# A change to a kernel

A Trainium2 kernel in raw Bass. Each change is traced through the code before it is run; then its result is given, and at the end why.

## The inputs

From the reference program:

~~~python
kernel_name = 'mk_cond_seq_d2_seqx_r8_58cd03'
~~~

The reference program's inputs, by name, type and shape:

~~~text
x: float32 [2, 512, 128]
cond_1024: float32 [2, 128]
L0_cond_ln1_g: float32 [128]
L0_cond_ln1_b: float32 [128]
L0_cond_ln2_g: float32 [128]
L0_cond_ln2_b: float32 [128]
L0_cond_ada_w: float32 [128, 768]
L0_cond_ada_b: float32 [768]
L0_cond_grid_wq: float32 [128, 128]
L0_cond_grid_wk: float32 [128, 128]
L0_cond_grid_wv: float32 [128, 128]
L0_cond_grid_wo: float32 [128, 128]
L0_cond_reg_wq: float32 [128, 128]
L0_cond_reg_wk: float32 [128, 128]
L0_cond_reg_wv: float32 [128, 128]
L0_cond_reg_wo: float32 [128, 128]
L0_cond_ent_wq: float32 [128, 128]
L0_cond_ent_wk: float32 [128, 128]
L0_cond_ent_wv: float32 [128, 128]
L0_cond_ent_wo: float32 [128, 128]
L0_cond_sem_wq: float32 [128, 128]
L0_cond_sem_wk: float32 [128, 128]
L0_cond_sem_wv: float32 [128, 128]
L0_cond_sem_wo: float32 [128, 128]
L0_cond_fus_wg: float32 [512, 4]
L0_cond_fus_bg: float32 [4]
L0_cond_fus_wo: float32 [128, 128]
L0_cond_ffn_w1: float32 [128, 512]
L0_cond_ffn_w2: float32 [512, 128]
L0_cond_ffn_w3: float32 [128, 512]
L1_cond_norm_g: float32 [128]
L1_cond_norm_b: float32 [128]
L1_cond_Wq: float32 [128, 128]
L1_cond_bq: float32 [128]
L1_cond_Wk: float32 [128, 128]
L1_cond_bk: float32 [128]
L1_cond_Wv: float32 [128, 128]
L1_cond_bv: float32 [128]
L1_cond_emb_W: float32 [128, 256]
L1_cond_emb_b: float32 [256]
L1_cond_sn_g: float32 [128]
L1_cond_sn_b: float32 [128]
L1_cond_out_W: float32 [128, 128]
L1_cond_out_b: float32 [128]
~~~

## The kernel

This version passes the check below. Parts that the changes do not touch are left out, as marked.

~~~python
from contextlib import ExitStack
import concourse.bass as bass
from concourse import mybir
F32 = mybir.dt.float32
BF16 = mybir.dt.bfloat16
ALU = mybir.AluOpType
ACT = mybir.ActivationFunctionType
AX = mybir.AxisListType
P = 128
B, S, D = 2, 512, 128
T = B * S
NT = T // P
QT = S // P
H, DH = 16, 8
G = 4
NG = H // G
F = 512
FT = F // P
# ... lines 19 to 41 stand in the diff
            return ctx.enter_context(nc.sbuf_tensor(name, shape, dt))
        def sem(name):
            return ctx.enter_context(nc.semaphore(name))
        qk_dram = [[nc.dram_tensor(f"qk_{t}{s}", [B * NG, G, DH, TERMS, S], BF16).ap() for s in "kq"] for t in "gs"]
        x_sb = sb("x_sb", [P, NT, D])
        pa = sb("pa", [P, A_END])
# ... lines 48 to 55 stand in the diff
        vb = sb("vb", [P, 4, QT, G, VW])
        prod = sb("prod", [P, 5 * NT * D])
        parts_mem = sb("parts", [P, 4, 3, B, S], BF16)
        kv = sb("kv", [P, 5, 2, NT, D])
        ql = sb("ql", [P, 2, NT, D])
        o_sb = sb("o_sb", [P, 2, QT, B * NG + 1, G * DH])
# ... lines 62 to 68 stand in the diff
        bst = sb("bst", [P, NT, 6])
        rstd = sb("rstd", [P, 4, NT])
# ... lines 71 to 77 left out
        ls = sb("ls", [P, 5 * NT * H])
        lsm = sb("lsm", [P, 2, NT * H])
        wop = sb("wop", [P, B, 4, D + 4])
        a_buf = parts_mem[:, :, :, :, :].rearrange("p a b c d -> p (a b c d)")[:, 0:8192].bitcast(F32) \
# ... lines 82 to 85 left out
        pv = prod[:, :].rearrange("p (n t d) -> p n t d", n=5, t=NT)
        o_loc = pv[:, 1:4:2]
        woT_sb = oev[:, :].rearrange("p (i c) -> p i c", i=4)
# ... lines 89 to 95 stand in the diff
        th = kvf[:, 4096:5120].rearrange("p (n s) -> p n s", n=2)
        hv = kvf[:, 5120:6144].rearrange("p (n s) -> p n s", n=2)
# ... lines 98 to 116 left out
        OUT_BANKS = ((0, 1, 7), (2, 3, 4), (0, 1, 6), (0, 1, 7))
        OW = D + 4
        LAST = ((0, 1, 7), (2, 3, 4))
        ps = ctx.enter_context(nc.psum_tensor("ps", [P, 8, 512], F32))
        def bank(i):
            return ps[:, i, :]
        names = """warm_in warmed x0_in x1_in pa_in wqk_in wb_in wo_in wc_in rw_in cst_in grid0_out sem0_out
# ... lines 124 to 129 left out
          var3 rstd3 xh3_ready xT3 nx3 qv_mm k_mm q_max qv_ready q_exp k_max k_exp kt_mm kt_sb ctx_mm ctx_sb qT qT_sb
          yl_mm var4 rstd4 xh4_ready xT4 h4 h4_tanh u4 z_mm o_ready gb_ready""".split()
# ... lines 132 to 138 stand in the diff
                count[0] += 1
                ins.then_inc(s, 1)
                eng.wait_ge(s, count[0])
# ... lines 142 to 145 left out
        def _(sp):
            xs = x.rearrange("b (t p) d -> b p t d", p=P)
            sp.dma_start(x_sb[:, 0:QT, :], xs[0]).then_inc(sm["x0_in"], 16)
            sp.dma_start(pa[:, :], pk_a).then_inc(sm["pa_in"], 16)
            sp.dma_start(x_sb[:, QT:NT, :], xs[1]).then_inc(sm["x1_in"], 16)
            sp.dma_start(wb[:, 0:512], pk_b[:, 0:512]).then_inc(sm["wqk_in"], 16)
# ... lines 152 to 159 stand in the diff
            def parts_out(i):
                b, n = i // 4, i % 4
                ty, side = n // 2, n % 2
                dst = qk_dram[ty][side].rearrange("(b g) h d j q -> b (g h d) j q", b=B)[b]
                runs = ((5, 1, 0), (3, 2, 0), (0, 3, 0)) if side else ((0, 3, 0), (3, 2, 1), (5, 1, 2))
                for k, (j0, c, first) in enumerate(runs):
                    sp.wait_ge(sm[f"part{k + 1}"], i + 1)
                    src = parts_mem[:, n, first:first + (c if side else 1), b, :]
                    sp.dma_start(dst[:, j0:j0 + c, :], src if side else src.broadcast_to([P, c, S])) \
# ... lines 169 to 183 stand in the diff
                    far = P - 1 - edge
                    end = (NT - 1) * (edge > 0)
                    for dst, src in ((kv[to:to + BULK, slot], kv[at:at + BULK, 1]),
                                     (kv[to + BULK:to + P - 1, slot], kv[at + BULK:at + P - 1, 1]),
                                     (kv[edge:edge + 1, slot, :, tile_to:tile_to + NT - 1],
                                      kv[far:far + 1, 1, :, tile_at:tile_at + NT - 1]),
                                     (kv[edge:edge + 1, slot, :, end], kv[edge:edge + 1, 1, :, end])):
# ... lines 191 to 197 stand in the diff
            sp.wait_ge(qk_out[1][0], OUTS)
            load(1, 0)
            for i in range(4, 8):
# ... lines 201 to 221 stand in the diff
                sp.dma_start(dst[:, pair], x_sb[:, 2 * pair:2 * pair + 2, :]).then_inc(sm["out_done"], 16)
            sp.wait_ge(sm["out_done"], 16 * (NT // 2))
        @block.gpsimd
        def _(gp):
            link = chainer(gp, sm["gp_chain"])
            link(gp.memset(mhalf[:, :], -0.5))
            def inv_std(k, eps, t0, t1, var, ready):
                gp.wait_ge(*var)
                link(gp.tensor_scalar(rstd[:, k, t0:t1], mv[:, k, t0:t1, 1], eps, None, ALU.add))
                gp.tensor_tensor(rstd[:, k, t0:t1], rstd[:, k, t0:t1], mhalf[:, t0:t1], ALU.pow).then_inc(ready, 1)
            for b in range(B):
                inv_std(0, 1e-6, QT * b, QT * (b + 1), (sm["var1"], b + 1), sm["rstd1"])
            gp.memset(vb[:, :, :, :, :], 1.0).then_inc(sm["ones_set"], 1)
            gp.wait_ge(sm["nx_ready"], 2)
# ... lines 236 to 249 stand in the diff
                ins = gp.tensor_tensor(pv[:, n], kv[:, n, 0], ql[:, 0 if n < 3 else 1], ALU.mult)
            link(ins)
            pg = prod[:, :].rearrange("p (g d) -> p g d", d=DH)
            link(gp.tensor_tensor(pg[:, :, 0:4], pg[:, :, 0:4], pg[:, :, 4:8], ALU.add))
            link(gp.tensor_tensor(pg[:, :, 0:2], pg[:, :, 0:2], pg[:, :, 2:4], ALU.add))
# ... lines 255 to 284 stand in the diff
            link(gp.tensor_tensor(cgb, cond, rw[:, R_OB:R_OB + P].unsqueeze(1).broadcast_to([P, B, D]), ALU.mult))
            for b in range(B):
                inv_std(1, 1e-6, QT * b, QT * (b + 1), (sm["var2"], b + 1), sm["rstd2"])
            for b in range(B):
                inv_std(2, 1e-5, QT * b, QT * (b + 1), (sm["var3"], b + 1), sm["rstd3"])
                t = slice(QT * b, QT * (b + 1))
                gp.wait_ge(sm["x2_done"], b + 1)
# ... lines 292 to 295 left out
        def max_evac(act, step, par):
            act.wait_ge(sm["mt_ready"], step + 1)
            act.activation(mrow[:, par, :], bank(7)[0:3 * G, 0:S // 2].bitcast(BF16), ACT.Copy).then_inc(sm["mt_evac"], 1)
        @block.scalar
        def _(act):
            link = chainer(act, sm["act_chain"])
            act.sem_inc(sm["st_free"], 2)
# ... lines 303 to 320 left out
            for t in range(NT):
                act.wait_ge(sm["tok_mm"], t + 1)
                bk = bank(2 + t % 4)
# ... lines 324 to 332 left out
            for j in range(NT, 3 * NT):
                act.wait_ge(sm["tok_mm"], j + 1)
                src = bank(2 + j % 4)
                if j < 2 * NT:
                    dst = kv[:, 1:4:2, :, j - NT, :]
                    act.activation(dst, src.rearrange("p (n a d) -> p n a d", n=2, a=2), ACT.Copy).then_inc(sm["tok_act"], 1)
# ... lines 339 to 341 left out
                if j == 15:
                    max_evac(act, 0, 0)
            def o_evac(n):
# ... lines 345 to 377 stand in the diff
                act.activation(nT[:, b, :], bank((5, 0)[b]), ACT.Identity, scale=ga[:, 1, b:b + 1],
# ... lines 379 to 393 left out
            def q_exp(b):
                act.wait_ge(sm["q_max"], b + 1)
                qb = q_sb[:, QT * b:QT * (b + 1), :]
                act.activation(qb, qb, ACT.Exp).then_inc(sm["q_exp"], 1)
# ... lines 398 to 444 left out
        def _(dve):
            link = chainer(dve, sm["dve_chain"])
# ... lines 447 to 461 left out
            dve.tensor_copy(silb[:, :, :], sil[:, 2, :].unsqueeze(2).broadcast_to([P, B, P])).then_inc(sm["silb_ready"], 1)
# ... lines 463 to 475 left out
            dve.tensor_tensor(ba[:, :, :], ba[:, :, :], ada[:, 3:6, :], ALU.add).then_inc(sm["ga_ready"], 1)
# ... lines 477 to 480 left out
            dve.tensor_scalar(gr[:, :, D:2 * D], gr[:, :, D:2 * D], 0.5, None, ALU.mult).then_inc(sm["gr_ready"], 1)
            for i in range(9):
                if i < 8:
# ... lines 484 to 487 left out
                    dve.scalar_tensor_tensor(resid[i % 3], bank(4 + n), SCALE if n % 2 else 1.0, parts_mem[:, n, 0, b, :],
                                             ALU.mult, ALU.subtract).then_inc(sm["resid1"], 1)
                if i >= 1:
                    b, n = (i - 1) // 4, (i - 1) % 4
                    dve.wait_ge(sm["resid1"], i)
# ... lines 493 to 519 stand in the diff
                dve.reciprocal(orec[:, :].unsqueeze(2), t7[:, :, DH:DH + 1]).then_inc(sm["o_rec"], 1)
# ... lines 521 to 527 stand in the diff
                i, n, bk = ((0, 3, 6), (3, 1, 7))[k // 3]
                src = bank(bk)[:, 0:n * (D + 4)].rearrange("p (i c) -> p i c", i=n)
# ... lines 530 to 538 left out
                if k == 5:
                    ins.then_inc(sm["fold_sb"], 1)
                    dve.wait_ge(sm["fold_sb"], 1)
# ... lines 542 to 576 stand in the diff
                dve.wait_ge(sm["p_mm"], 2 * (k + 1))
# ... lines 578 to 586 left out
            def x1_pair(k):
                g = gate[:, k]
                dve.wait_ge(sm["gate_exp"], k + 1)
# ... lines 590 to 592 left out
                for m in range(8):
# ... lines 594 to 597 left out
                    src = bank(OUT_BANKS[k][j])[:, OW * i:OW * i + D] if i < 3 else \
# ... lines 599 to 608 left out
            def xhat(k, b, src, var, inv, ready):
                dve.wait_ge(inv, b + 1)
                dve.wait_ge(var, b + 1)
                for t in range(QT):
                    normalise(k, QT * b + t, xh[:, QT * b + t, :], src[:, t, :]).then_inc(ready, 1)
# ... lines 614 to 619 left out
            def stats2(b):
                dve.wait_ge(sm["x1_step"], 16 * (b + 1))
# ... lines 622 to 634 stand in the diff
                dve.scalar_tensor_tensor(hv[:, n % 2], th[:, n % 2], 1.0, bank(2 + 2 * (n % 2)), ALU.add, ALU.mult) \
# ... lines 636 to 638 left out
                dve.tensor_tensor(u_sb[:, f, b, :], hv[:, n % 2], bank(3 + 2 * (n % 2)), ALU.mult).then_inc(sm["u_ready"], 1)
            def x2(b):
# ... lines 641 to 644 left out
                dve.tensor_tensor(tiles(b), tiles(b), hb, ALU.add).then_inc(sm["x2_done"], 1)
# ... lines 646 to 649 left out
            def k_max(b):
# ... lines 651 to 654 left out
                dve.tensor_tensor(k[:, 2:3], pa[:, C_BK:C_BK + 1], k[:, 1:2], ALU.subtract).then_inc(sm["k_max"], 1)
# ... lines 656 to 748 left out
        def _(pe):
            pe.sem_inc(sm["ot_ready"], 1)
            pe.sem_inc(sm["a_free"], 2)
# ... lines 752 to 778 left out
            def token_product(j, halves=(0, 1)):
                dst = bank(2 + j % 4)
# ... lines 781 to 791 left out
                side, c = (nxb, 512 * (1 + j // NT)) if j < 2 * NT else (nxs, 1280)
# ... lines 793 to 816 left out
            def fold():
                pe.wait_ge(sm["woT_sb"], 1)
                for i in range(4):
                    dst = bank(6 + i // 3)[:, (D + 4) * (i % 3):(D + 4) * (i % 3 + 1)]
                    pe.matmul(dst[:, 0:D], woT_sb[:, i, :], wc[:, W_FWO:W_FWO + D], start=True, stop=True)
# ... lines 822 to 849 stand in the diff
                    ins = pe.matmul(bank(6)[VW * h:VW * (h + 1), q], vb[:, u, kt, h, :],
                                    a_buf[:, kt % 2, h, q], start=kt == 0 and half == 0, stop=kt == QT - 1 and half == 1)
# ... lines 852 to 869 stand in the diff
            pe.wait_ge(sm["gr_ready"], 1)
# ... lines 871 to 877 stand in the diff
                    if step == 0 and r == 7:
# ... lines 879 to 889 stand in the diff
                    pe.wait_ge(sm["loc_out"], 1)
                    pe.wait_ge(sm["s_max"], 16 * STEPS)
                elif t == QT:
                    pe.wait_ge(sm["o_norm"], STEPS + 1)
                elif t not in (1, QT + 1):
                    pe.wait_ge(sm["oT_sb"], t - 1)
                def tile(ty):
                    first = b * NG + 1
                    return o_sb[:, ty, q, first:first + NG, :].rearrange("p g c -> p (g c)")
                srcs = [tile(0), o_loc[:, 0, t, :], o_loc[:, 1, t, :], tile(1)]
                for i, src in enumerate(srcs):
                    ins = pe.transpose(bank((t % 2, 5 + t % 2 * 2)[b])[:, P * i:P * (i + 1)], src, ident)
                ins.then_inc(sm["oT"], 1)
            def out_product(t):
                k, j = t // 2, t % 2
                pe.wait_ge(sm["oT_sb"], (QT, QT, NT, NT)[k])
                if k == 0:
                    pe.wait_ge(sm["o_norm"], STEPS)
                elif k >= 2:
                    pe.wait_ge(sm["x1_step"], 8 if k == 2 else 24)
                    pe.wait_ge(sm["o_evac"], STEPS + 1)
                for i in range(4):
                    bk, c = (OUT_BANKS[k][j], OW * i) if i < 3 else (OUT_BANKS[k][2], OW * j)
# ... lines 913 to 960 stand in the diff
                if n >= 2:
# ... lines 962 to 1017 left out
            def xT2(b):
                pe.wait_ge(sm["oT_sb"], NT)
# ... lines 1020 to 1022 left out
            def xT4(b):
# ... lines 1024 to 1030 stand in the diff
            pe.wait_ge(sm["x1_step"], 8)
            pe.wait_ge(sm["o_evac"], STEPS + 1)
# ... lines 1033 to 1037 left out
            pe.wait_ge(sm["oT_sb"], NT)
# ... lines 1039 to 1087 left out
def _constants():
    import numpy as np
# ... lines 1090 to 1097 stand in the diff
        kside[3 * t + 1] = -s * at
        kside[3 * t + 2] = s
# ... lines 1100 to 1115 stand in the diff
        if t % QT == 0:
# ... lines 1117 to 1124 stand in the diff
    from concourse.bass_utils import run_bass_kernel_spmd as run
# ... lines 1126 to 1132 stand in the diff
    cond = a["cond_1024"]
    cols = np.stack([l0["ln1_g"], l0["ln2_g"], l1["sn_g"], l0["ln1_b"], l0["ln2_b"], l1["sn_b"], l1["norm_g"], l1["norm_b"],
                     l1["bk"], cond[0], cond[1], block(ab, 1), block(ab, 4), block(eb, 0), block(ab, 0), block(ab, 3),
                     block(eb, 1)], 1)
    pk_a = np.concatenate([cols, block(aw, 1), block(aw, 4), block(ew, 0), block(aw, 0), block(aw, 3), block(ew, 1),
                           block(aw, 2), block(aw, 5), eye, hmask, lmask], 1)
    pk_b = np.concatenate([l0["grid_wk"], l0["grid_wq"], l0["sem_wk"], l0["sem_wq"],
# ... lines 1140 to 1142 left out
    w2 = l0["ffn_w2"].reshape(FT, P, D).transpose(1, 0, 2).reshape(P, FT * D)
    pk_c = np.concatenate([l0["grid_wo"], l0["reg_wo"], l0["ent_wo"], l0["sem_wo"], l0["fus_wo"], fwg,
# ... lines 1145 to 1151 stand in the diff
    args.append(nc.dram_tensor("out", (B, S, D), F32, kind="ExternalOutput").ap())
    program(nc, *args)
    r = run(nc, [arrays], core_ids=[0])
    return r.results[0]["out"]
~~~

## The check

Each version is built for the chip and then run in the instruction-level simulator with its race detector on. The run must end, and the outputs must be finite and agree with the reference within bounds. A version can fail by a data race, a semaphore race, a deadlock, NaN or inf, wrong values, a read of memory that it has not written, or a refusal by the build. The simulator fills memory that was never written with NaN and refuses most reads of bytes that still belong to an earlier tile.

## Change 1, to the kernel above

~~~diff
--- before.py
+++ after.py
@@ -19,23 +19,27 @@
 SCALE = 1.0 / DH ** 0.5
 TERMS = 6
 DATA = TERMS * DH
-MROW = 64
+HALF = P // 2
+BIAS = 3 * QT
+MROW = DATA + BIAS
+PARTS = 3
+CROWS = HALF - DATA
 OUTS = 16 * 2 * 3
-LOADS = 16 * (2 + 1)
-ROWS = MROW + 3 * G
+LOADS = 16 * 2 * 2
 STEPS = 2 * B * NG
 VW = 32
 WARM = 20
-LOOPED = STEPS // 4 - 1
 T_AT = (5, 7, 9, 11)
-O_AT = (6, 7)
+O_AT = (10, 11)
 BULK = 112
+HEADS = (1, 0, 3, 2)
+LOC_SOFT = 3
 C_GAIN, C_BIAS, C_NG, C_NB, C_BK, C_COND, C_ADA, C_END = 0, 3, 6, 7, 8, 9, 11, 17
 A_W, A_GW, A_ID, A_HM, A_LM, A_END = (C_END + n for n in (0, 768, 1024, 1152, 1280, 1304))
 R_G, R_BQ, R_BV, R_OB, R_COND, R_FB, R_END = 0, 256, 384, 512, 640, 896, 900
 W_WO, W_FWO, W_FWG, W_W1, W_W3, W_W2, W_QV, W_K, W_OUT, W_END = (
     0, 512, 640, 656, 1168, 1680, 2192, 2448, 2576, 2704)
-def program(nc, x, pk_a, pk_b, pk_c, rows, cst_bf, stk_c, stk_o, out):
+def program(nc, x, pk_a, pk_b, pk_c, rows, cst_bf, stk_c, out):
     ctx = ExitStack()
     with ctx:
         def sb(name, shape, dt=F32):
@@ -48,8 +52,8 @@
         wb = sb("wb", [P, 1536])
         wc = sb("wc", [P, W_END])
         rw = sb("rw", [P, R_END])
-        cb = sb("cb", [P, 2 * P], BF16)
-        stk = sb("stk", [ROWS, 4, 2, G, S], BF16)
+        cb = sb("cb", [P, 6 * P], BF16)
+        stk = sb("stk", [P, 4, 2, G // 2, S], BF16)
         nxb = sb("nx", [P, B, S])
         nxs = sb("nxs", [P, B, S])
         vc = sb("vc", [P, 2, B * NG, QT, G * DH])
@@ -62,7 +66,7 @@
         oev = sb("oev", [P, S])
         mneg = sb("mneg", [P, 2, G * QT])
         mres = sb("mres", [P, 2, G * QT])
-        mprt = sb("mprt", [P, 2, QT, 3, G], BF16)
+        mprt = sb("mprt", [P, 2, QT, G, PARTS], BF16)
         mrow = sb("mrow", [G * 3, 2, S], BF16)
         orec = sb("orec", [P, QT * G])
         mv = sb("mv", [P, 4, NT, 2])
@@ -89,7 +93,11 @@
         ident = pa[:, A_ID:A_ID + P]
         hmask = pa[:, A_HM:A_HM + P]
         lmask = pa[:, A_LM:A_LM + 3 * NT]
-        ident_b, diag_b = cb[:, 0:P], cb[:, P:2 * P]
+        ident_b = cb[:, 0:P]
+        def ident_h(half, f):
+            return cb[HALF * half:HALF * (half + 1), P * (2 + f):P * (3 + f)]
+        def diag_h(half, f):
+            return cb[HALF * half:HALF * (half + 1), P * (4 + f):P * (5 + f)]
         oT_sb = kvf[:, 0:2048].rearrange("p (n i c) -> p n i c", n=QT, i=4)
         xh = kvf[:, 2048:3072].rearrange("p (t d) -> p t d", t=NT)
         nT = kvf[:, 3072:4096].rearrange("p (b s) -> p b s", b=B)
@@ -132,7 +140,7 @@
         sm = {n: sem(n) for n in names}
         load_done = [sem(f"load_done{u}") for u in range(4)]
         v_done = [sem(f"v_done{u}") for u in range(4)]
-        m_done = [sem(f"m_done{u}") for u in range(4)]
+        m_done = [[sem(f"m_done{u}_{p}") for p in range(2)] for u in range(4)]
         def chainer(eng, s):
             count = [0]
             def link(ins):
@@ -152,8 +160,8 @@
             sp.dma_start(rw[:, :], rows).then_inc(sm["rw_in"], 16)
             sp.dma_start(wb[:, 512:1536], pk_b[:, 512:1536]).then_inc(sm["wb_in"], 16)
             stk_r = stk[:, :, :, :, :].rearrange("r a b c d -> r (a b c d)")
-            sp.dma_start(stk_r[DATA:MROW, :], stk_c).then_inc(sm["cst_in"], 16)
-            sp.dma_start(stk_r[MROW:ROWS, :], stk_o).then_inc(sm["cst_in"], 16)
+            for half in range(2):
+                sp.dma_start(stk_r[HALF * half + DATA:HALF * (half + 1), :], stk_c).then_inc(sm["cst_in"], 16)
             sp.dma_start(cb[:, :], cst_bf).then_inc(sm["cst_in"], 16)
             sp.dma_start(wc[:, 0:W_W1], pk_c[:, 0:W_W1]).then_inc(sm["wo_in"], 16)
             sp.dma_start(wc[:, W_W1:W_END], pk_c[:, W_W1:W_END]).then_inc(sm["wc_in"], 16)
@@ -169,15 +177,17 @@
                         .then_inc(qk_out[ty][b], 16)
             def load(u, bg):
                 for side in range(2):
-                    src = qk_dram[u % 2][side].rearrange("n h d j q -> n (d j) h q")
-                    sp.dma_start(stk[0:DATA, u, side, :, :], src[bass.ds(bg, 1)].rearrange("o r h q -> (o r) h q")) \
-                        .then_inc(load_done[u], 16)
-                sp.dma_start(stk[MROW:ROWS, u, 1, :, :].rearrange("r h q -> r (h q)"), stk_o[:, G * S:2 * G * S]) \
-                    .then_inc(load_done[u], 16)
-            def max_rows(step, u):
+                    src = qk_dram[u % 2][side].rearrange("n (p s) d j q -> n s (d j) p q", s=2)
+                    for half in range(2):
+                        sp.dma_start(stk[HALF * half:HALF * half + DATA, u, side, :, :], src[bg, half]) \
+                            .then_inc(load_done[u], 16)
+            def max_rows(step):
+                u = step % 4
                 sp.wait_ge(sm["mt_evac"], step + 1)
-                sp.dma_start(stk[MROW:ROWS, u, 1, :, :],
-                             mrow[:, u % 2, :].unsqueeze(1).broadcast_to([3 * G, G, S])).then_inc(m_done[u], 16)
+                for h in HEADS:
+                    at = HALF * (h % 2) + MROW
+                    sp.dma_start(stk[at:at + PARTS, u, 1, h // 2, :],
+                                 mrow[PARTS * h:PARTS * (h + 1), u % 2, :]).then_inc(m_done[u][h // 2], 16)
             def neighbours():
                 sp.wait_ge(sm["tok_act"], 3 * NT)
                 for slot, to, at, edge, tile_to, tile_at in ((0, 1, 0, 0, 1, 0), (2, 0, 1, P - 1, 0, 1)):
@@ -191,7 +201,6 @@
                         sp.dma_start(dst, src).then_inc(sm["kv_moved"], 16)
             for i in range(3):
                 parts_out(i)
-            sp.wait_ge(sm["cst_in"], 48)
             sp.wait_ge(qk_out[0][0], OUTS)
             load(0, 0)
             parts_out(3)
@@ -201,21 +210,16 @@
                 parts_out(i)
             for u in range(2, 4):
                 load(u, 1)
-            max_rows(0, 0)
+            max_rows(0)
             neighbours()
             for ty in range(2):
                 sp.wait_ge(qk_out[ty][1], OUTS)
-            def steps(it, last):
-                for u in range(4):
-                    n = 4 * it + u
-                    if not (last and u == 3):
-                        max_rows(n + 1, (u + 1) % 4)
-                    if not last:
-                        sp.wait_ge(sm["a_free"], 2 + 4 * (n + 1))
-                        load(u, 2 * (it + 1) + u // 2)
-            with sp.Fori(0, LOOPED) as it:
-                steps(it, False)
-            steps(LOOPED, True)
+            for n in range(STEPS):
+                if n + 1 < STEPS:
+                    max_rows(n + 1)
+                if n + 4 < STEPS:
+                    sp.wait_ge(sm["a_free"], 2 + 4 * (n + 1))
+                    load(n % 4, (n + 4) // 2)
             for pair in range(NT // 2):
                 sp.wait_ge(sm["o_ready"], pair + 1)
                 dst = out.rearrange("b (n t p) d -> p (b n) t d", n=2, p=P)
@@ -236,14 +240,30 @@
             for par in range(2):
                 gp.tensor_copy(nxs[:, :, par::2], nxb[:, :, 1 - par::2]).then_inc(sm["nxs_ready"], 1)
             l5 = ls[:, :].rearrange("p (n c) -> p n c", n=5)
-            def spread_v(u, bg):
-                gp.tensor_copy(vb[:, u, :, :, 0:DH].rearrange("p k h (o c) -> p o k h c", o=1),
-                               vc[:, u % 2, bass.ds(bg, 1)].rearrange("p o k (h c) -> p o k h c", h=G)) \
-                    .then_inc(v_done[u], 1)
+            def spread_v(n):
+                u, bg = n % 4, n // 2
+                gp.tensor_copy(vb[:, u, :, :, 0:DH].rearrange("p k h c -> p k h c"),
+                               vc[:, u % 2, bg].rearrange("p k (h c) -> p k h c", h=G)).then_inc(v_done[u], 1)
+            def split(step):
+                par = step % 2
+                m = mneg[:, par, :].rearrange("p (q h) -> p q h", h=G)
+                r = mres[:, par, :].rearrange("p (q h) -> p q h", h=G)
+                gp.wait_ge(sm["s_max"], 16 * (step + 1))
+                if step >= 2:
+                    gp.wait_ge(sm["mt_ready"], step - 1)
+                gp.tensor_copy(mprt[:, par, :, :, 0], m).then_inc(sm["split_step"], 1)
+                gp.wait_ge(sm["split_step"], 3 * step + 1)
+                gp.tensor_tensor(r, m, mprt[:, par, :, :, 0], ALU.subtract).then_inc(sm["split_step"], 1)
+                gp.wait_ge(sm["split_step"], 3 * step + 2)
+                gp.tensor_copy(mprt[:, par, :, :, 1], r).then_inc(sm["split_step"], 1)
+                gp.wait_ge(sm["split_step"], 3 * step + 3)
+                gp.tensor_tensor(mprt[:, par, :, :, 2], r, mprt[:, par, :, :, 1], ALU.subtract).then_inc(sm["m_split"], 1)
             gp.wait_ge(sm["ones_set"], 1)
             gp.wait_ge(sm["tok_act"], 2 * NT)
-            for u in range(4):
-                spread_v(u, u // 2)
+            for n in range(4):
+                spread_v(n)
+            split(0)
+            split(1)
             gp.wait_ge(sm["tok_act"], 4 * NT)
             gp.wait_ge(sm["kv_moved"], 16 * 8)
             for n in range(5):
@@ -255,30 +275,43 @@
             link(gp.tensor_tensor(ls[:, :].unsqueeze(2), pg[:, :, 0:1], pg[:, :, 1:2], ALU.add))
             lr = ls[:, 0:3 * NT * H].rearrange("p (n h) -> p n h", h=H)
             gp.tensor_tensor(lr, lr, lmask.unsqueeze(2).broadcast_to([P, 3 * NT, H]), ALU.add).then_inc(sm["loc_scores"], 1)
-            with gp.Fori(0, LOOPED) as it:
-                for u in range(4):
-                    gp.wait_ge(sm["a_free"], 2 + 4 * (4 * it + u + 1))
-                    spread_v(u, 2 * (it + 1) + u // 2)
-            gp.wait_ge(sm["loc_max"], 1)
-            gp.tensor_tensor(l5[:, 0:3, :], l5[:, 0:3, :], lsm[:, 0:1, :].broadcast_to([P, 3, NT * H]), ALU.subtract)
-            gp.tensor_tensor(l5[:, 3:5, :], l5[:, 3:5, :], lsm[:, 1:2, :].broadcast_to([P, 2, NT * H]), ALU.subtract) \
-                .then_inc(sm["loc_soft"], 1)
-            gp.wait_ge(sm["loc_exp"], 1)
-            link(gp.tensor_tensor(lsm[:, :, :], l5[:, 0:4:3, :], l5[:, 1:5:3, :], ALU.add))
-            gp.tensor_tensor(lsm[:, 0, :], lsm[:, 0, :], l5[:, 2, :], ALU.add).then_inc(sm["loc_sum"], 1)
-            for n in range(5):
+            def local_weights(n):
                 w = ls[:, n * NT * H:(n + 1) * NT * H].unsqueeze(2).broadcast_to([P, NT * H, DH])
-                ins = gp.tensor_tensor(pv[:, n].rearrange("p t (h d) -> p (t h) d", d=DH),
-                                       kv[:, n, 1].rearrange("p t (h d) -> p (t h) d", d=DH), w, ALU.mult)
-            link(ins)
-            link(gp.tensor_tensor(pv[:, 0], pv[:, 0], pv[:, 1], ALU.add))
-            gp.tensor_tensor(o_loc[:, 0], pv[:, 0], pv[:, 2], ALU.add)
-            link(gp.tensor_tensor(o_loc[:, 1], pv[:, 3], pv[:, 4], ALU.add))
-            gp.wait_ge(sm["loc_inv"], 4)
-            for a in range(2):
-                o8 = o_loc[:, a].rearrange("p t (h d) -> p (t h) d", d=DH)
-                ins = gp.tensor_tensor(o8, o8, lsm[:, a, :].unsqueeze(2).broadcast_to([P, NT * H, DH]), ALU.mult)
-            ins.then_inc(sm["loc_out"], 1)
+                link(gp.tensor_tensor(pv[:, n].rearrange("p t (h d) -> p (t h) d", d=DH),
+                                      kv[:, n, 1].rearrange("p t (h d) -> p (t h) d", d=DH), w, ALU.mult))
+            def local_part(n):
+                if n == LOC_SOFT:
+                    gp.wait_ge(sm["loc_max"], 1)
+                    gp.tensor_tensor(l5[:, 0:3, :], l5[:, 0:3, :], lsm[:, 0:1, :].broadcast_to([P, 3, NT * H]), ALU.subtract)
+                    gp.tensor_tensor(l5[:, 3:5, :], l5[:, 3:5, :], lsm[:, 1:2, :].broadcast_to([P, 2, NT * H]),
+                                     ALU.subtract).then_inc(sm["loc_soft"], 1)
+                elif n == LOC_SOFT + 2:
+                    gp.wait_ge(sm["loc_exp"], 1)
+                    link(gp.tensor_tensor(lsm[:, :, :], l5[:, 0:4:3, :], l5[:, 1:5:3, :], ALU.add))
+                    gp.tensor_tensor(lsm[:, 0, :], lsm[:, 0, :], l5[:, 2, :], ALU.add).then_inc(sm["loc_sum"], 1)
+                    local_weights(0)
+                elif n == LOC_SOFT + 3:
+                    local_weights(1)
+                    local_weights(2)
+                elif n == LOC_SOFT + 4:
+                    local_weights(3)
+                    local_weights(4)
+                elif n == LOC_SOFT + 5:
+                    link(gp.tensor_tensor(pv[:, 0], pv[:, 0], pv[:, 1], ALU.add))
+                    gp.tensor_tensor(o_loc[:, 0], pv[:, 0], pv[:, 2], ALU.add)
+                    link(gp.tensor_tensor(o_loc[:, 1], pv[:, 3], pv[:, 4], ALU.add))
+                elif n == LOC_SOFT + 6:
+                    gp.wait_ge(sm["loc_inv"], 1)
+                    for a in range(2):
+                        o8 = o_loc[:, a].rearrange("p t (h d) -> p (t h) d", d=DH)
+                        ins = gp.tensor_tensor(o8, o8, lsm[:, a, :].unsqueeze(2).broadcast_to([P, NT * H, DH]), ALU.mult)
+                    ins.then_inc(sm["loc_out"], 1)
+            for n in range(STEPS - 2):
+                if n + 4 < STEPS:
+                    gp.wait_ge(sm["a_free"], 2 + 4 * (n + 1))
+                    spread_v(n + 4)
+                split(n + 2)
+                local_part(n)
             gp.wait_ge(sm["rw_in"], 16)
             cond = rw[:, R_COND:R_COND + 256].rearrange("p (b d) -> p b d", b=B)
             gp.tensor_scalar(cgh, cond, 0.5, None, ALU.mult)
@@ -345,33 +378,30 @@
                 act.wait_ge(sm["a_free"], 4 * n + 2)
                 act.wait_ge(sm["ot_ready"], n + 1)
                 act.activation(oev[:, :], bank(6), ACT.Copy).then_inc(sm["o_evac"], 1)
-            def steps(it, last):
-                for u in range(4):
-                    n = 4 * it + u
-                    for kt in range(QT):
-                        act.wait_ge(sm["a_free"], 4 * n + kt + 1)
-                        for p in range(2):
-                            act.wait_ge(sm["st_ready"], 8 * n + 2 * kt + p + 1)
-                            act.activation(a_buf[:, kt % 2, 2 * p:2 * p + 2, :], ps[:, 2 + 2 * p:4 + 2 * p, :], ACT.Exp) \
-                                .then_inc(sm["st_free"], 1)
-                            if kt == 0 and p == 1:
-                                o_evac(n)
-                            if kt == 2 and p == 1 and not (last and u == 3):
-                                max_evac(act, n + 1, (u + 1) % 2)
-                        if last and u == 0 and kt == 1:
-                            act.wait_ge(sm["loc_soft"], 1)
-                            act.activation(ls[:, :], ls[:, :], ACT.Exp).then_inc(sm["loc_exp"], 1)
-                        if last and u == 3 and kt == 2:
-                            gate_exp(0)
+            def step(n):
+                for kt in range(QT):
+                    act.wait_ge(sm["a_free"], 4 * n + kt + 1)
+                    for p in range(2):
+                        act.wait_ge(sm["st_ready"], 8 * n + 2 * kt + p + 1)
+                        act.activation(a_buf[:, kt % 2, 2 * p:2 * p + 2, :], ps[:, 2 + 2 * p:4 + 2 * p, :], ACT.Exp) \
+                            .then_inc(sm["st_free"], 1)
+                        if kt == 0 and p == 1:
+                            o_evac(n)
+                        if kt == 1 and p == 0 and n + 1 < STEPS:
+                            max_evac(act, n + 1, (n + 1) % 2)
+                    if n == LOC_SOFT + 1 and kt == 0:
+                        act.wait_ge(sm["loc_soft"], 1)
+                        act.activation(ls[:, :], ls[:, :], ACT.Exp).then_inc(sm["loc_exp"], 1)
+                    if n == STEPS - 1 and kt == 3:
+                        gate_exp(0)
             def gate_exp(k):
                 act.wait_ge(sm["logits"], k + 1)
                 act.activation(gate[:, k], gate[:, k], ACT.Exp).then_inc(sm["gate_exp"], 1)
             act.wait_ge(sm["grid1_out"], OUTS)
             act.wait_ge(sm["sem1_out"], OUTS)
             act.wait_ge(sm["primed"], 1)
-            with act.Fori(0, LOOPED) as it:
-                steps(it, False)
-            steps(LOOPED, True)
+            for n in range(STEPS):
+                step(n)
             o_evac(STEPS)
             def nx2(b):
                 act.wait_ge(sm["xT2"], b + 1)
@@ -493,27 +523,12 @@
                     dve.wait_ge(sm["part2"], i)
                     dve.tensor_tensor(parts_mem[:, n, 2, b, :], resid[(i - 1) % 3], parts_mem[:, n, 1, b, :], ALU.subtract) \
                         .then_inc(sm["part3"], 1)
-            def row_max(step, r, par):
+            def row_max(step, r):
+                if r == 0 and step >= 2:
+                    dve.wait_ge(sm["m_split"], step - 1)
                 dve.wait_ge(sm["s_ready"], 16 * step + r + 1)
-                dve.tensor_reduce(mneg[:, par, r:r + 1], bank(r % 2), AX.X, ALU.max, negate=True) \
+                dve.tensor_reduce(mneg[:, step % 2, r:r + 1], bank(r % 2), AX.X, ALU.max, negate=True) \
                     .then_inc(sm["s_max"], 1)
-            def split(step, par, k):
-                m = mneg[:, par, :].rearrange("p (h q) -> p q h", h=G)
-                r = mres[:, par, :].rearrange("p (h q) -> p q h", h=G)
-                if k == 0:
-                    dve.wait_ge(sm["s_max"], 16 * (step + 1))
-                else:
-                    dve.wait_ge(sm["split_step"], 4 * step + k)
-                if k == 0:
-                    dve.tensor_copy(mprt[:, par, :, 0, :], m).then_inc(sm["split_step"], 1)
-                elif k == 1:
-                    dve.tensor_tensor(r, m, mprt[:, par, :, 0, :], ALU.subtract).then_inc(sm["split_step"], 1)
-                elif k == 2:
-                    dve.tensor_copy(mprt[:, par, :, 1, :], r).then_inc(sm["split_step"], 1)
-                elif k == 3:
-                    dve.tensor_tensor(r, r, mprt[:, par, :, 1, :], ALU.subtract).then_inc(sm["split_step"], 1)
-                else:
-                    dve.tensor_copy(mprt[:, par, :, 2, :], r).then_inc(sm["m_split"], 1)
             def o_inv(n):
                 t7 = bank(7).rearrange("p (n c) -> p n c", c=VW)
                 dve.wait_ge(sm["ot_ready"], n + 2)
@@ -521,7 +536,7 @@
             def o_norm(n, ty, slot):
                 t4d = bank(7).rearrange("p (q h c) -> p q h c", q=QT, c=VW)
                 dve.wait_ge(sm["o_rec"], n + 1)
-                dst = o_sb[:, ty, :, bass.ds(slot, 1), :].rearrange("p q o (h d) -> p q (o h) d", d=DH)
+                dst = o_sb[:, ty, :, slot, :].rearrange("p q (h d) -> p q h d", d=DH)
                 inv = orec[:, :].rearrange("p (q h) -> p q h", q=QT).unsqueeze(3).broadcast_to([P, QT, G, DH])
                 dve.tensor_tensor(dst, t4d[:, :, :, 0:DH], inv, ALU.mult).then_inc(sm["o_norm"], 1)
             def fold(k):
@@ -542,35 +557,30 @@
                     dve.memset(bank(6), 1.0).then_inc(sm["primed"], 1)
             for step in range(2):
                 for r in range(4 * G):
-                    row_max(step, r, step)
-                    if step == 1 and r < 5:
-                        split(0, 0, r)
+                    row_max(step, r)
                     if step == 0 and 8 <= r < 14:
                         fold(r - 8)
-            def steps(it, last):
-                for u in range(4):
-                    n = 4 * it + u
-                    ahead = not (last and u >= 2)
-                    for kt in range(QT):
-                        for r in range(4 * kt, 4 * kt + 4):
-                            if ahead:
-                                row_max(n + 2, r, u % 2)
-                            if r < 5 and not (last and u == 3):
-                                split(n + 1, (u + 1) % 2, r)
-                            if r == 4:
-                                o_inv(n)
-                            if r == 5:
-                                o_norm(n, (u + 1) % 2, 2 * it + (u + 1) // 2)
-                            if last and u == 2 and r in T_AT:
-                                t = T_AT.index(r)
-                                dve.wait_ge(sm["oT"], t + 1)
-                                dve.tensor_copy(oT_sb[:, t], bank(t % 2).rearrange("p (i c) -> p i c", i=4)) \
-                                    .then_inc(sm["oT_sb"], 1)
-                            if last and (u, r) in ((0, 11), (0, 15), (1, 3), (1, 7)):
-                                c = NT * H // 4 * (2 * u + (r % 8 == 7 or r == 15))
-                                dve.wait_ge(sm["loc_sum"], 1)
-                                dve.reciprocal(lsm[:, :, c:c + NT * H // 4], lsm[:, :, c:c + NT * H // 4]) \
-                                    .then_inc(sm["loc_inv"], 1)
+            def step_max(n):
+                ahead = n + 2 < STEPS
+                for r in range(4 * G):
+                    if ahead:
+                        row_max(n + 2, r)
+                    if r == 8:
+                        o_inv(n)
+                    if r == 9:
+                        o_norm(n, (n + 1) % 2, (n + 1) // 2)
+                    if n == LOC_SOFT and r == 3:
+                        dve.wait_ge(sm["loc_scores"], 1)
+                        link(dve.tensor_tensor(lsm[:, :, :], l5[:, 0:4:3, :], l5[:, 1:5:3, :], ALU.max))
+                        dve.tensor_tensor(lsm[:, 0, :], lsm[:, 0, :], l5[:, 2, :], ALU.max).then_inc(sm["loc_max"], 1)
+                    if n == LOC_SOFT + 4 and r == 3:
+                        dve.wait_ge(sm["loc_sum"], 1)
+                        dve.reciprocal(lsm[:, :, :], lsm[:, :, :]).then_inc(sm["loc_inv"], 1)
+                    if n == STEPS - 2 and r in T_AT:
+                        t = T_AT.index(r)
+                        dve.wait_ge(sm["oT"], t + 1)
+                        dve.tensor_copy(oT_sb[:, t], bank(t % 2).rearrange("p (i c) -> p i c", i=4)) \
+                            .then_inc(sm["oT_sb"], 1)
             def gate_logits(k):
                 g, g3 = gate[:, k], gate_3[:, k]
                 b0, _, b3 = OUT_BANKS[k]
@@ -622,13 +632,9 @@
                 norm_stats(1, b, tiles(b), sm["var2"], done=2)
             def xh2(b):
                 xhat(1, b, tiles(b), sm["var2"], sm["rstd2"], sm["xh2_ready"])
-            with dve.Fori(0, LOOPED) as it:
-                steps(it, False)
             l5 = ls[:, :].rearrange("p (n c) -> p n c", n=5)
-            dve.wait_ge(sm["loc_scores"], 1)
-            link(dve.tensor_tensor(lsm[:, :, :], l5[:, 0:4:3, :], l5[:, 1:5:3, :], ALU.max))
-            dve.tensor_tensor(lsm[:, 0, :], lsm[:, 0, :], l5[:, 2, :], ALU.max).then_inc(sm["loc_max"], 1)
-            steps(LOOPED, True)
+            for n in range(STEPS):
+                step_max(n)
             def ffn(b, f):
                 n = FT * b + f
                 dve.wait_ge(sm["h_tanh"], n + 1)
@@ -822,28 +828,45 @@
                     ins = pe.matmul(dst[:, D:D + 4], woT_sb[:, i, :], wc[:, W_FWG + 4 * i:W_FWG + 4 * (i + 1)],
                                     start=True, stop=True)
                 ins.then_inc(sm["fold_mm"], 1)
-            def score(u, r, step):
-                h, q = r // QT, r % QT
+            def score(step, r):
+                u, half, q, pair = step % 4, r % 2, r // G, r % G // 2
+                at = HALF * half
                 dst = bank(r % 2)
-                if step is not None:
+                if 16 * step + r >= 2:
                     pe.wait_ge(sm["s_max"], 16 * step + r - 1)
-                ins = pe.matmul(dst, stk[:, u, 1, h, P * q:P * (q + 1)], stk[:, u, 0, h, :], start=True, stop=u % 2 == 1)
-                if u % 2 == 0:
-                    ins = pe.matmul(dst[:, P * q:P * (q + 1)], ident_b, diag_b, start=False, stop=True)
-                ins.then_inc(sm["s_ready"], 1)
-            def score_t(u, kt, h, step):
-                if h % 2 == 0:
-                    pe.wait_ge(sm["st_free"], 8 * step + 2 * kt + h // 2 + 1)
-                dst = bank(2 + h)
-                ins = pe.matmul(dst, stk[:, u, 0, h, P * kt:P * (kt + 1)], stk[:, u, 1, h, :], start=True, stop=u % 2 == 1)
-                if u % 2 == 0:
-                    ins = pe.matmul(dst[:, P * kt:P * (kt + 1)], ident_b, diag_b, start=False, stop=True)
-                if h % 2 == 1:
+                ins = pe.matmul(dst, stk[at:at + MROW, u, 1, pair, P * q:P * (q + 1)], stk[at:at + MROW, u, 0, pair, :],
+                                start=True, stop=u % 2 == 1)
+                if u % 2 == 1:
+                    ins.then_inc(sm["s_ready"], 1)
+            def score_diag(step, r, f):
+                half, q = r % 2, r // G
+                if step % 2 == 0:
+                    ins = pe.matmul(bank(r % 2)[:, P * q:P * (q + 1)], ident_h(half, f), diag_h(half, f),
+                                    start=False, stop=f == 1)
+                    if f == 1:
+                        ins.then_inc(sm["s_ready"], 1)
+            def score_t(step, kt, h):
+                u, half, pair = step % 4, h % 2, h // 2
+                at = HALF * half
+                if half == 1:
+                    pe.wait_ge(sm["st_free"], 8 * step + 2 * kt + pair + 1)
+                ins = pe.matmul(bank(2 + h), stk[at:at + MROW + PARTS, u, 0, pair, P * kt:P * (kt + 1)],
+                                stk[at:at + MROW + PARTS, u, 1, pair, :], start=True, stop=u % 2 == 1)
+                if u % 2 == 1 and half == 0:
                     ins.then_inc(sm["st_ready"], 1)
-            def weighted(u, kt, step, half):
+            def score_t_diag(step, kt, h, f):
+                half = h % 2
+                if step % 2 == 0:
+                    ins = pe.matmul(bank(2 + h)[:, P * kt:P * (kt + 1)], ident_h(half, f), diag_h(half, f),
+                                    start=False, stop=f == 1)
+                    if half == 0 and f == 1:
+                        ins.then_inc(sm["st_ready"], 1)
+            def weighted(step, kt, half):
+                u = step % 4
                 if half == 0:
                     pe.wait_ge(sm["st_free"], 2 + 8 * step + 2 * kt + 2)
                     if kt == 0:
+                        pe.wait_ge(v_done[u], step // 4 + 1)
                         pe.wait_ge(sm["o_evac"], step + 1)
                 q = slice(S // 2 * half, S // 2 * (half + 1))
                 for h in range(G):
@@ -852,18 +875,23 @@
                 if half == 1:
                     ins.then_inc(sm["a_free"], 1)
             def o_back(n):
-                pe.wait_ge(sm["mt_evac"], n + 1)
+                if n + 1 < STEPS:
+                    pe.wait_ge(sm["mt_evac"], n + 2)
+                else:
+                    pe.wait_ge(sm["o_norm"], n)
                 pe.wait_ge(sm["o_evac"], n + 1)
                 for q in range(QT):
                     ins = pe.transpose(bank(7)[:, P * q:P * (q + 1)], oev[:, P * q:P * (q + 1)], ident)
                 ins.then_inc(sm["ot_ready"], 1)
-            def max_t(step, par, normed):
+            def max_t(step):
                 pe.wait_ge(sm["m_split"], step + 1)
-                if normed is not None:
-                    pe.wait_ge(sm["o_norm"], normed)
+                if step >= 2:
+                    pe.wait_ge(sm["o_norm"], step - 1)
+                elif step == 1:
+                    pe.wait_ge(sm["mt_evac"], 1)
                 for q in range(QT):
-                    ins = pe.transpose(bank(7)[0:3 * G, P // 2 * q:P // 2 * (q + 1)].bitcast(BF16),
-                                       mprt[:, par, q].rearrange("p c h -> p (c h)"), ident_b)
+                    ins = pe.transpose(bank(7)[0:PARTS * G, HALF * q:HALF * (q + 1)].bitcast(BF16),
+                                       mprt[:, step % 2, q].rearrange("p h c -> p (h c)"), ident_b)
                 ins.then_inc(sm["mt_ready"], 1)
             pe.wait_ge(sm["cst_in"], 48)
             pe.wait_ge(sm["nxs_ready"], 2)
@@ -871,7 +899,9 @@
             for step in range(2):
                 pe.wait_ge(load_done[step], LOADS)
                 for r in range(4 * G):
-                    score(step, r, step if 16 * step + r >= 2 else None)
+                    score(step, r)
+                    for f in range(2):
+                        score_diag(step, r, f)
                     token_unit(16 * step + r)
                     if step == 0 and r == 3:
                         wo_transposes()
@@ -879,11 +909,14 @@
                         fold()
                     if step == 1 and r == 8:
                         pe.wait_ge(sm["fold_sb"], 1)
-                        max_t(0, 0, None)
-            pe.wait_ge(m_done[0], 16)
+                        max_t(0)
             pe.wait_ge(sm["tok_act"], 4 * NT)
-            for h in range(G):
-                score_t(0, 0, h, 0)
+            for h in HEADS:
+                if h % 2 == 1:
+                    pe.wait_ge(m_done[0][h // 2], 32)
+                score_t(0, 0, h)
+                for f in range(2):
+                    score_t_diag(0, 0, h, f)
             def out_t(t):
                 b, q = t // QT, t % QT
                 if t == 0:
@@ -913,48 +946,43 @@
                     ins = pe.matmul(bank(bk)[:, c:c + OW], oT_sb[:, t % QT, i, :], wop[:, t // QT, i, :],
                                     start=True, stop=True)
                 ins.then_inc(sm["p_mm"], 1)
-            def steps(it, last):
-                for u in range(4):
-                    n = 4 * it + u
-                    ahead = not (last and u >= 2)
-                    w = (u + 2) % 4
-                    for kt in range(QT):
-                        if kt == 0 and ahead:
-                            pe.wait_ge(load_done[w], LOADS * (it + 1 + (u >= 2)))
-                        more = not (last and u == 3 and kt == 3)
-                        if kt == 3 and more:
-                            pe.wait_ge(m_done[(u + 1) % 4], 16 * (it + 1 + (u == 3)))
-                        def st(h):
-                            if more and kt < 3:
-                                score_t(u, kt + 1, h, n)
-                            elif more:
-                                score_t((u + 1) % 4, 0, h, n + 1)
-                        def s(i):
-                            if ahead:
-                                score(w, 4 * kt + i, n + 2)
-                            elif u == 2 and 4 * kt + i in T_AT:
-                                out_t(T_AT.index(4 * kt + i))
-                            elif u == 3 and 4 * kt + i in O_AT:
-                                out_product(O_AT.index(4 * kt + i))
-                        s(0)
-                        st(0)
-                        st(1)
-                        s(1)
-                        if kt == 0:
-                            pe.wait_ge(v_done[u], it + 1)
-                        weighted(u, kt, n, 0)
-                        s(2)
-                        st(2)
-                        st(3)
-                        s(3)
-                        if kt == 1 and not (last and u == 3):
-                            max_t(n + 1, (u + 1) % 2, n + 1)
-                        weighted(u, kt, n, 1)
-                        if kt == 0:
-                            o_back(n)
-            with pe.Fori(0, LOOPED) as it:
-                steps(it, False)
-            steps(LOOPED, True)
+            def score_pair(n, kt, j):
+                s, t = (n + 2, 4 * kt + j), (n, kt + 1, HEADS[j])
+                if kt == QT - 1:
+                    t = (n + 1, 0, HEADS[j])
+                    if n + 1 < STEPS and j % 2 == 0:
+                        pe.wait_ge(m_done[(n + 1) % 4][j // 2], 32 * ((n + 1) // 4 + 1))
+                ahead, more = n + 2 < STEPS, t[0] < STEPS
+                if ahead:
+                    score(*s)
+                if more:
+                    score_t(*t)
+                for f in range(2):
+                    if ahead:
+                        score_diag(*s, f)
+                    if more:
+                        score_t_diag(*t, f)
+                r = 4 * kt + j
+                if n == STEPS - 2 and r in T_AT:
+                    out_t(T_AT.index(r))
+                elif n == STEPS - 1 and r in O_AT:
+                    out_product(O_AT.index(r))
+            def step(n):
+                for kt in range(QT):
+                    if kt == 0 and n + 2 < STEPS:
+                        pe.wait_ge(load_done[(n + 2) % 4], LOADS * ((n + 2) // 4 + 1))
+                    score_pair(n, kt, 0)
+                    score_pair(n, kt, 1)
+                    weighted(n, kt, 0)
+                    score_pair(n, kt, 2)
+                    score_pair(n, kt, 3)
+                    weighted(n, kt, 1)
+                    if kt == 0 and n + 1 < STEPS:
+                        max_t(n + 1)
+                    if kt == 1:
+                        o_back(n)
+            for n in range(STEPS):
+                step(n)
             def h_products(b, f):
                 n = FT * b + f
                 pe.wait_ge(sm["nx2"], b + 1)
@@ -1024,7 +1052,7 @@
                 transposes(LAST[b][0], xh, sm["xT4"], sm["xh4_ready"], QT * b)
             def keep_warm(bk, n):
                 for _ in range(n):
-                    pe.matmul(bank(bk)[:, 0:2 * P], ident_b, cb[:, :], start=True, stop=True)
+                    pe.matmul(bank(bk)[:, 0:2 * P], ident_b, cb[:, 0:2 * P], start=True, stop=True)
             pe.wait_ge(sm["wc_in"], 16)
             for t in range(2, QT):
                 out_product(t)
@@ -1090,8 +1118,8 @@
     bf = mybir.dt.np(BF16)
     tok = np.arange(S)
     tile, at = tok // P, tok % P
-    kside = np.zeros((MROW - DATA, S), np.float32)
-    qside = np.zeros((MROW - DATA, S), np.float32)
+    kside = np.zeros((BIAS, S), np.float32)
+    qside = np.zeros((BIAS, S), np.float32)
     for t in range(QT):
         s = np.sign(tile - t).astype(np.float32)
         kside[3 * t] = -s * P * (tile - t)
@@ -1100,16 +1128,16 @@
         qside[3 * t] = tile == t
         qside[3 * t + 1] = tile == t
         qside[3 * t + 2] = (tile == t) * at
-    stk_c = np.zeros((MROW - DATA, 4, 2, G, S), np.float32)
+    stk_c = np.zeros((CROWS, 4, 2, G // 2, S), np.float32)
     for u in (0, 2):
-        stk_c[:, u, 0] = kside[:, None, :]
-        stk_c[:, u, 1] = qside[:, None, :]
-    stk_o = np.zeros((3, G, 4, 2, G, S), np.float32)
-    for h in range(G):
-        stk_o[:, h, :, 0, h] = 1.0
+        stk_c[:BIAS, u, 0] = kside[:, None, :]
+        stk_c[:BIAS, u, 1] = qside[:, None, :]
+    stk_c[BIAS:BIAS + PARTS, :, 0] = 1.0
     i = np.arange(P)
     diag = -np.abs(i[:, None] - i[None, :]).astype(np.float32)
-    cst_bf = np.concatenate([np.eye(P, dtype=np.float32), diag], 1)
+    eye = np.eye(P, dtype=np.float32)
+    halves = [np.concatenate([m[HALF * f:HALF * (f + 1)]] * 2, 0) for m in (eye, diag) for f in range(2)]
+    cst_bf = np.concatenate([eye, diag] + halves, 1)
     hmask = (i[:, None] // DH == i[None, :] // DH).astype(np.float32)
     lmask = np.zeros((P, 3, NT), np.float32)
     for t in range(NT):
@@ -1117,8 +1145,7 @@
             lmask[0, 0, t] = -1e9
         if t % QT == QT - 1:
             lmask[P - 1, 2, t] = -1e9
-    return (np.eye(P, dtype=np.float32), hmask, lmask.reshape(P, 3 * NT), cst_bf.astype(bf),
-            stk_c.reshape(MROW - DATA, -1).astype(bf), stk_o.reshape(3 * G, -1).astype(bf))
+    return eye, hmask, lmask.reshape(P, 3 * NT), cst_bf.astype(bf), stk_c.reshape(CROWS, -1).astype(bf)
 def kernel(**inputs):
     import numpy as np
     import concourse.bacc as bacc
@@ -1126,7 +1153,7 @@
     a = {k: np.asarray(v) for k, v in inputs.items()}
     l0 = {k[8:]: v for k, v in a.items() if k.startswith("L0_cond_")}
     l1 = {k[8:]: v for k, v in a.items() if k.startswith("L1_cond_")}
-    eye, hmask, lmask, cst_bf, stk_c, stk_o = _constants()
+    eye, hmask, lmask, cst_bf, stk_c = _constants()
     def block(w, j):
         return w[..., P * j:P * (j + 1)]
     aw, ab, ew, eb = l0["ada_w"], l0["ada_b"], l1["emb_W"], l1["emb_b"]
@@ -1145,7 +1172,7 @@
                            l0["ffn_w1"], l0["ffn_w3"], w2, l1["Wq"], l1["Wv"], l1["Wk"], l1["out_W"]], 1)
     row = np.concatenate([block(ab, 2), block(ab, 5), l1["bq"], l1["bv"], l1["out_b"], cond[0], cond[1], l0["fus_bg"]])
     arrays = {"x": a["x"], "pk_a": pk_a, "pk_b": pk_b, "pk_c": pk_c, "rows": np.broadcast_to(row, (P, R_END)),
-              "cst_bf": cst_bf, "stk_c": stk_c, "stk_o": stk_o}
+              "cst_bf": cst_bf, "stk_c": stk_c}
     arrays = {k: np.ascontiguousarray(v) for k, v in arrays.items()}
     nc = bacc.Bacc("TRN2", target_bir_lowering=False, num_devices=1)
     args = [nc.dram_tensor(k, v.shape, mybir.dt.from_np(v.dtype), kind="ExternalInput").ap() for k, v in arrays.items()]
~~~

### Trace

1. Hunks in order.
- Constants: HALF=64, BIAS=12, MROW=60, CROWS=16, LOADS=64, O_AT, HEADS, LOC_SOFT.
- `cb` is 6·P wide, `stk` [P,4,2,2,S], `mprt` ordered (q,h,c), with `ident_h`/`diag_h` added.
- `m_done` becomes 4×2 semaphores.
- SP: constants per half, `load`, `max_rows`, and the `cst_in` wait dropped. Loops are unrolled on all engines.
- GpSimd takes `split` and the spread-out local attention.
- ACT: `max_evac` at kt 1, `gate_exp` at kt 3.
- DVE: `row_max`, `step_max`, a single `loc_inv`.
- PE: 64-row `score`, `score_t`, diagonals, `o_back` at kt 1, `max_t` at kt 0, `score_pair`.
- Host: `stk_c`, `cst_bf`; `stk_o` gone.

2. Layout of `stk`. `load` views heads as `(p s)`, so head h=2p+s goes to half s, pair p. Rows are 0..47 and 64..111; source `src[bg, half]` is 48×2×512, as is the destination. `stk_c` fills rows 48..63 and 112..127, 16 rows × 8192 elements, and 4·2·2·512 is 8192. Max rows sit at 60..62 and 124..126. Every row that `score` (60 rows) and `score_t` (63 rows) read has a writer.

3. Arithmetic. `score` takes `q=r//G` and head r%4, so r=4q+h; `split` reads `"p (q h) -> p q h"`, which matches. `max_t` flattens (h c), so head h fills mrow rows 3h..3h+2, which `mrow[PARTS * h:PARTS * (h + 1)...]` sends out. Side 0 holds 1.0 in rows 60..62, so `score_t` adds −max per query. The diagonals: blocks 2,3 of cb hold eye rows 0..63 and 64..127, each repeated in both halves, and blocks 4,5 the same for diag. The sum over f is eyeᵀ·diag, the whole diagonal.

4. Do the two row tiles meet in a PSUM bank? The PSUM page of the Trainium skill forbids different row tiles in one bank at once. Half 0 scores write bank 0 and half 1 bank 1; `score_t` puts odd heads in 3,5 and even heads in 2,4. Diagonals keep their half's bank. HEADS pairs opposite halves in distinct banks, so they stay apart. In even steps each score's `start=True` is followed in its own bank only by its own two additions.

5. Is st_ready early for the odd head? HEADS issues 1 then 0; the increment is on head 0's last matmul. The TensorE page states that matmuls complete in program order, so head 1 has landed. For u even the increment is on head 0's f=1 diagonal. The st_free wait is on the odd head, issued first: 8·step+2·kt+pair+1, with 2 primed, is exactly the preceding exp of that pair.

6. Loads and max rows. Four DMAs give 64 = LOADS per use. Step n+2 waits 64·((n+2)//4+1): n=0 gives 64, n=2 (u=0) gives 128, n=13 gives 256. `load(n % 4, (n + 4) // 2)` follows a_free 2+4(n+1), after all score_t reads of step n. `m_done[u][pair]` gets 32 per use, full counts only; the waits are 32 for steps 0..3 and 128 for 12..15. Could max_rows(n+1) overwrite rows still read by step n−3? It waits mt_evac n+2, behind max_t(n+1) in PE step n.

7. The removed `sp.wait_ge(sm["cst_in"], 48)`. max_rows(0) writes rows that the constant DMA wrote. It waits mt_evac 1, thus mt_ready, thus PE, whose `pe.wait_ge(sm["cst_in"], 48)` stands before any score. Loads touch other partitions. Ordered.

8. `split` on GpSimd. Each of its four operations waits for the last by split_step 3·step+1..3. Operands are SBUF only, legal for this engine. Rewriting mprt for step waits mt_ready step−1, after max_t(step−2) read it; that also implies m_split of step−2, so `mres` is free. DVE's `row_max` r=0 waits m_split step−1 before reusing mneg. At startup, max_t(0) needs split(0), behind tok_act 16; the kv waits at 3·NT and 4·NT suggest two increments for each of the first eight tokens, but those lines and `token_unit` are left out. As far as printed, no dependence runs back.

9. Bank 7 in a middle trip, n=5. PE ends kt 0 with max_t(6), waiting o_norm 5, that is o_norm(4) done. ACT copies at kt 1, p 0. PE's o_back(5) at the end of kt 1 waits mt_evac 7 and o_evac 6. DVE runs o_inv(5) at r=8 and o_norm(5) at r=9. max_t(7) waits o_norm 6. n=0: max_t(1) waits mt_evac 1. n=15: no max_t, and o_back waits o_norm 15, o_norm(14). Every handover is closed.

10. Is there a cycle? max_t(n+1) needs split(n+1), GpSimd trip n−1, which waits a_free 2+4n, all weighted of step n−1, and s_max of DVE step n−1: both earlier. PE score r=11 needs row_max r=9, after o_inv at r=8, whose ot_ready came at kt 1. ACT's max_evac follows the kt 1, p 0 exp, and weighted kt 0 needs only kt 0 exps plus o_evac(n), which precede it. No cycle.

11. Local attention. DVE step 3 waits loc_scores, made before GpSimd's loop; GpSimd trip 3 gets loc_max and signals loc_soft; ACT exponentiates in step 4; trip 5 waits loc_exp and signals loc_sum; DVE step 7 inverts; trip 9 waits loc_inv 1, one increment only. GpSimd trip 3 needs PE step 3 and DVE step 3, not ACT step 4. Trips 5 to 8 chain by `link`. Unlinked neighbours write slices that the other does not touch.

12. Tail. Step 14: out_t at r=5,7,9,11 uses banks 0,1; the first waits s_max 256, later ones oT_sb. DVE copies in the same order, with o_back(14) issued before out_t(2). Step 15: out_product at r=10,11 waits o_norm 16, met by o_norm(15) at r=9 after o_back(15); bank 7 is then free. gate_exp(0) after kt 3 waits logits from DVE after its loop, which needs p_mm 2; the kt 3 exps are already issued, so the last weighted runs. `l5` is assigned before `step_max` is called.

13. Space: stk falls from 32 KiB to 16 KiB a partition while cb grows 1 KiB. Four more semaphores; the total is not visible but the growth is small.

14. Weighing: no fault followed to an end. The riskiest new access is the 64-row matmul pair sharing the array; it is closed by `bank(r % 2)` with `half = r % 2` and `bank(2 + h)`. The startup max_t(0) chain through GpSimd, with its hidden lines, carries the remaining doubt. The forecast is a pass.

Verdict before the run: it passes the check (chance of passing: 80 in 100).

### Result

The version passed the check. It also gave the right result on a Trainium2 chip.

## Why change 1 passed

A near version failed with a data race:

~~~text
PsumBankConflict: PSUM bank conflict (core 0): PE WRITE(ps) and the earlier DVE READ(ps) both use PSUM bank 7, partitions 0-31, and nothing orders them: the earlier instruction is DVE instruction #348 and engine PE is only synchronized with DVE instructions through #346.
Prior Instruction I-1831 : DVE TensorTensor wait:S[o_rec]>=15 out=[dt.float32@o_sb_set+1376:[[2304, 128], [288, 4], [1, 32]]] in=[dt.float32@ps_set+3584:[[4096, 128], [32, 16], [1, 8]], dt.float32@orec_set:[[16, 128], [1, 16], [0, 8]]] op=AluOpType.mult  update:S[o_norm]++1
[cut]
~~~

From that version to this one:

~~~diff
--- before.py
+++ after.py
@@ -876,5 +876,8 @@
                     ins.then_inc(sm["a_free"], 1)
             def o_back(n):
-                pe.wait_ge(sm["mt_evac"], min(n + 2, STEPS))
+                if n + 1 < STEPS:
+                    pe.wait_ge(sm["mt_evac"], n + 2)
+                else:
+                    pe.wait_ge(sm["o_norm"], n)
                 pe.wait_ge(sm["o_evac"], n + 1)
                 for q in range(QT):
~~~

Bank 7 is where the near version broke. It carries the transposed maxima, `o_back`'s output and DVE's reads in `o_inv` and `o_norm`.

For every step with `n + 1 < STEPS`, `max_t(n + 1)` runs on PE before `o_back(n)`. Its `pe.wait_ge(sm["o_norm"], step - 1)` then proves that `o_norm(n - 1)` has finished reading; step 0 has no earlier `o_norm`. The last step has no following `max_t`, so `o_back(15)` needs its own wait: `pe.wait_ge(sm["o_norm"], n)`, value 15, which means `o_norm(14)` is done.

The near version had only `min(n + 2, STEPS)`, that is `mt_evac` 16, which step 14's `o_back` had already awaited. PE's newest wait on `o_norm` was then 14, from `max_t(15)`.

The message names a DVE `TensorTensor` with `wait:S[o_rec]>=15` and an update of `o_norm`. That is `o_norm(14)`, reading bank 7 while an unordered PE write uses it. The message as printed does not show the PE instruction; it is a transpose of `o_back(15)`, since the two versions differ only in that call's wait. The `o_norm` 16 wait in `out_product` comes after `o_back(15)`, too late to help.

The rule is in the message and on the PSUM page: two engines must not use one bank and quadrant at once.

The trace in hindsight. The forecast was right. Step 9 decided it: it names the last step's missing `max_t` and the `o_norm` 15 wait that replaces it. Step 14 ranked the row-tile pair as the riskiest access instead; the near run shows that bank 7 was one wait away from a race.

Step 12 is false in "the first waits s_max 256, later ones oT_sb": `out_t(1)` takes no wait of its own, being excluded by `t not in (1, QT + 1)`. In step 14 only `out_t(2)` and `out_t(3)` wait `oT_sb`, at 1 and 2. PE's earlier waits still cover `out_t(1)`.

Step 10 is false in "weighted kt 0 needs only kt 0 exps plus o_evac(n)": it also takes `pe.wait_ge(v_done[u], step // 4 + 1)`, which `spread_v(n)` on GpSimd meets, in trip n - 4 for n of 4 or more.

Step 8 rested on left-out lines for the `tok_act` count and `token_unit`; the result settles that startup does not hang.

To carry over. When a loop's bank handover is protected by a wait inside the next step's work, check the last step, where that work is absent, and confirm a separate wait for the bank's last reader.
